# A change to a kernel

A Trainium2 kernel in raw Bass. Each change is traced through the code before it is run; then its result is given, and at the end why.

## The inputs

From the reference program:

~~~python
kernel_name = 'mk_seq_postln_d2_jaxref_r8_0b02cb'
~~~

The reference program's inputs, by name, type and shape:

~~~text
L0_attn_x: float32 [32, 256, 128]
L0_attn_W_in: float32 [256, 128]
L0_attn_conv_w: float32 [128, 4]
L0_attn_conv_b: float32 [128]
L0_attn_W_dt: float32 [128, 128]
L0_attn_b_dt: float32 [128]
L0_attn_A_log: float32 [128, 16]
L0_attn_Bp: float32 [128, 16]
L0_attn_Cp: float32 [128, 16]
L0_attn_Dp: float32 [128]
L0_attn_W_out: float32 [128, 128]
L0_ffn_w1_w: float32 [512, 128]
L0_ffn_w1_s: float32 [512]
L0_ffn_w2_w: float32 [512, 128]
L0_ffn_w2_s: float32 [512]
L0_ffn_h1_w: float32 [512, 512]
L0_ffn_h1_s: float32 [512]
L0_ffn_h2_w: float32 [512, 512]
L0_ffn_h2_s: float32 [512]
L0_ffn_w3_w: float32 [128, 512]
L0_ffn_w3_s: float32 [128]
L1_attn_Wq: float32 [128, 1024]
L1_attn_Wk: float32 [128, 1024]
L1_attn_Wv: float32 [128, 1024]
L1_attn_W_pre_th: float32 [16, 16]
L1_attn_W_post_th: float32 [16, 16]
L1_attn_mem_k: float32 [16, 4, 64]
L1_attn_mem_v: float32 [16, 4, 64]
L1_attn_head_scale_params: float32 [1, 16, 1, 1]
L1_attn_Wg: float32 [128, 1024]
L1_attn_bg: float32 [1024]
L1_attn_Wo: float32 [1024, 128]
L1_ffn_w1_w: float32 [512, 128]
L1_ffn_w1_s: float32 [512]
L1_ffn_w2_w: float32 [512, 128]
L1_ffn_w2_s: float32 [512]
L1_ffn_h1_w: float32 [512, 512]
L1_ffn_h1_s: float32 [512]
L1_ffn_h2_w: float32 [512, 512]
L1_ffn_h2_s: float32 [512]
L1_ffn_w3_w: float32 [128, 512]
L1_ffn_w3_s: float32 [128]
~~~

## The kernel

This version passes the check below. Parts that the changes do not touch are left out, as marked.

~~~python
from contextlib import ExitStack
import numpy as np
import concourse.bass as bass
from concourse import mybir
F32 = mybir.dt.float32
ALU = mybir.AluOpType
ACT = mybir.ActivationFunctionType
AXIS = mybir.AxisListType
P = 128
SEQS, SEQ = 32, 256
STATES, TAPS = 16, 4
HID = 512
# ... lines 13 to 15 left out
IC = INNER // P
# ... lines 17 to 41 left out
    def sem(self, name):
        return self.ctx.enter_context(self.nc.semaphore(name))
# ... lines 44 to 68 left out
class Norm:
# ... lines 70 to 88 left out
    def act_root(self, act, k):
        k += self.base
        act.wait_ge(self.varied, k + 1)
        act.activation(self.var[:], self.right[:, 0:2], ACT.Identity, bias=self.eps[:]).then_inc(self.lifted, 1)
# ... lines 93 to 186 left out
class WideNorm:
    def __init__(self, room, sems, name, bank, meanmat, eps):
        self.bank, self.meanmat, self.eps = bank, meanmat, eps
# ... lines 190 to 214 left out
    def act_log(self, act, k):
# ... lines 216 to 218 left out
        act.activation(self.t[:], self.bank[:, SEQ:2 * SEQ], ACT.Ln, bias=self.eps[:]).then_inc(self.root.logged, 1)
# ... lines 220 to 416 left out
        pool.wait_ge(self.k_squared, 4 * b + 2 * t + 2)
        pool.tensor_scalar(self.k_sq[t][:], self.k_sq[t][:], NORM_EPS ** 2, 1.0, ALU.max, ALU.mult).then_inc(self.k_clipped, 1)
    def k_step(self, pool, b, t):
        self.k_root.pool_step(pool, 2 * b + t, self.k_sq[t][:], self.rk[t][:], self.k_t[t][:])
    def first_square(self, act, t, f):
        act.wait_ge(self.k_made, 2 * t + f + 1)
        if t:
            act.wait_ge(self.k_squared, f + 1)
        act.activation(self.sq[:, f, :], self.FRONT[f][:], ACT.Square).then_inc(self.first_squared, 1)
    def first_sum(self, dve, t, f):
        dve.wait_ge(self.first_squared, 2 * t + f + 1)
        dve.tensor_reduce(self.k_sq[t][:, 8 * f:8 * f + 8], self.sq[:, f, :].rearrange("p (h d) -> p h d", d=DH), AXIS.X,
                          ALU.add).then_inc(self.k_squared, 1)
    def first_scale(self, dve, t):
        dve.wait_ge(self.k_root.stepped, Root.STEPS * (t + 1))
        for f in range(2):
            by_head = self.rk[t][:, 8 * f:8 * f + 8].unsqueeze(2).to_broadcast([P, 8, DH])
            dve.tensor_tensor(self.ktok[t][:, f * 512:(f + 1) * 512].rearrange("p (h d) -> p h d", d=DH),
                              self.FRONT[f][:].rearrange("p (h d) -> p h d", d=DH), by_head, ALU.mult).then_inc(self.k_scaled, 1)
    def q_step(self, pool, b):
        self.q_root.pool_step(pool, b, self.q_sq[:], self.rq[:], self.q_t[:])
    def q_clip(self, dve, b):
        dve.wait_ge(self.q_turned, b + 1)
        dve.tensor_scalar(self.q_sq[:], self.Q_TURN[:, 0:2 * HEADS], NORM_EPS ** 2, None, ALU.max).then_inc(self.q_clipped, 1)
class Shared:
    def __init__(self, nc, ctx, d):
        room = self.room = Room(nc, ctx)
        self.d = d
        self.bank = [ctx.enter_context(nc.psum_tensor(f"bank{i}", [P, 512], F32)) for i in range(8)]
        self.x_mid = nc.dram_tensor("x_mid", [P, SEQS * SEQ], F32).ap()
        self.scan_in, self.weights0_in, self.weights1_in = room.sem("scan_in"), room.sem("weights0_in"), room.sem("weights1_in")
        self.ident, self.meanmat = room.sb("w_ident", [P, P]), room.sb("w_meanmat", [P, P])
        self.wq, self.wk, self.wv, self.wg = (room.sb(n, [P, INNER]) for n in ("w_wq", "w_wk", "w_wv", "w_wg"))
        self.wo = room.sb("w_wo", [P, IC, P])
        self.esel, self.stack = room.sb("w_esel", [P, IC, 32]), room.sb("w_stack", [P, HEADS])
        self.cenmat, self.eps = room.sb("w_cenmat", [P, P]), room.sb("eps", [P, 1])
        self.mask = room.sb("w_mask", [P, 3, 2 * QG])
        self.hv = room.sb("w_hv", [P, 2 * IC])
        self.mk = room.sb("w_mk", [HEADS * MEM, 2 * DH])
        bank = self.bank
        self.f1 = Ffn(room, (bank[2], bank[7]))
        self.front = Front(self, room, room, (bank[0], bank[1], bank[5]))
        self.pre, self.post = room.sb("pre", [P, P]), room.sb("post", [P, P])
        self.hh, self.wo_mean, self.mkv = room.sb("hh", [P, 2 * IC]), room.sb("wo_mean", [P, IC]), room.sb("mkv", [KM, 4])
        self.mk_root = Root(room, "mk")
        self.mk_stage, self.memk_ready, self.wo_ready = room.sem("mk_stage"), room.sem("memk_ready"), room.sem("wo_ready")
        self.cleared, self.mixes_in, self.pre_ready = room.sem("cleared"), room.sem("mixes_in"), room.sem("pre_ready")
        self.mid_out = room.sems("mid_out", 2)
        self.mixed_end = [room.sem(f"mixer_{e}_end") for e in ("pe", "act", "dve", "pool")]
    def load_block1(self, queue):
        parts = {"wq": self.wq, "wk": self.wk, "wv": self.wv, "wg": self.wg, "wo": self.wo, "esel": self.esel,
                 "mask": self.mask, "hv": self.hv, "mk": self.mk, "stack": self.stack}
        for name, t in parts.items():
            queue.dma_start(t[:], self.d[name]).then_inc(self.weights1_in, 16)
        self.f1.load(queue, self.d, self.weights1_in)
    WEIGHTS1 = 16 * (10 + Ffn.LOADS + 1)
def mixer_phase(nc, sh, ctx):
    d, bank, ident = sh.d, sh.bank, sh.ident
    sems, room = sh.room, Room(nc, ctx)
    w_in, w_res, w_dt, w_out = (room.sb("w_" + n, [P, P]) for n in ("w_inT", "w_resT", "w_dtT", "w_out"))
    vec, ssm, cenmat, eps = room.sb("w_vec", [P, 7]), room.sb("w_ssm", [P, 3 * STATES]), sh.cenmat, sh.eps
    f1_rows = room.sb("w_f1rows", [P, 4, HID])
    FBANK = bank[0]
    f0 = sh.f0 = Feed(room, sems, bank[3:8])
    f1, front, mkv, mk_root = sh.f1, sh.front, sh.mkv, sh.mk_root
    SCAN0, WEIGHTS0 = 16 * 9, 16 * Feed.LOADS
    conv_b, b_dt, Dp = vec[:, 4:5], vec[:, 5:6], vec[:, 6:7]
    w_outc = room.sb("w_outc", [P, P])
    neg_a, bc = room.sb("neg_a", [P, STATES]), room.sb("bc", [P, STATES])
    NX, ND, NH = 4, 20, 4
    x_in = room.sbs("x_in", [P, SEQ], NX)
    xp, taps = room.sbs("xp", [P, 4 + SEQ], 2), room.sbs("taps", [P, SEQ], 2)
    xc, delta, dx, y = (room.sbs(n, [P, SEQ], 2) for n in ("xc", "delta", "dx", "y"))
    sres = room.sbs("sres", [P, SEQ], 3)
    va, e_, u, err, lu, rl = (room.sb("sp_" + n, [P, SEQ]) for n in ("va", "e", "u", "err", "lu", "rl"))
    dA, hs = room.sbs("dA", [P, SEQ], ND), room.sbs("hs", [P, SEQ], NH)
    z = room.sb("z", [P, SEQ])
    x_a, x_b = room.sbs("x_a", [P, SEQ], 3), room.sbs("x_b", [P, SEQ], 2)
    na = sh.na = WideNorm(room, sems, "na", bank[1], sh.meanmat, eps)
    nb = sh.nb = WideNorm(room, sems, "nb", bank[2], sh.meanmat, eps)
# ... lines 497 to 502 stand in the diff
    absed, rectified, exped, logged = (sems.sem(n) for n in ("absed", "rectified", "sp_exped", "sp_logged"))
    plus_made, erred, parted, dx_made = (sems.sem(n) for n in ("plus_made", "erred", "parted", "dx_made"))
    delta_made, y_begun = sems.sem("delta_made"), sems.sem("y_begun")
    decayed, scanned, summed, z_made = (sems.sem(n) for n in ("decayed", "scanned", "summed", "z_made"))
    PERIODS, FOLD, LATE = SEQS + 5, 4, 13
# ... lines 508 to 514 stand in the diff
    def seq(b):
        return 0 <= b < SEQS
    def sync(sp):
        for name, t in (("w_inT", w_in), ("ident", ident), ("vec", vec), ("ssm", ssm), ("w_resT", w_res), ("w_dtT", w_dt),
                        ("w_out", w_out), ("cenmat", cenmat), ("meanmat", sh.meanmat)):
            sp.dma_start(t[:], d[name]).then_inc(sh.scan_in, 16)
        for p in range(-1, PERIODS):
            for b in ([0, 1] if p == -1 else [p + 2]):
                if not seq(b):
                    continue
                if b >= NX:
                    sp.wait_ge(na.centred, b - NX + 1)
                sp.dma_start(x_in[b % NX][:], d["xT"][:, b * SEQ:(b + 1) * SEQ]).then_inc(x_loaded[b % NX], 16)
                if b == 0:
                    f0.load(sp, d, sh.weights0_in)
            if p == 1:
                sh.load_block1(sp)
                sp.dma_start(f1_rows[:], d["f1rows"]).then_inc(sh.weights1_in, 16)
            if p == 2:
                sp.wait_ge(sh.cleared, 1)
                for q in range(QG):
                    s = slice(q * HEADS, (q + 1) * HEADS)
                    sp.dma_start(sh.pre[s, s], d["preT"]).then_inc(sh.mixes_in, 16)
                    sp.dma_start(sh.post[s, s], d["postT"]).then_inc(sh.mixes_in, 16)
            if p == 8:
                sp.wait_ge(sh.mid_out[0], 16)
                sp.dma_start(front.xb[0][:, MEM:], sh.x_mid[:, 0:SEQ]).then_inc(front.x_loaded[0], 16)
            if seq(p - 5):
                b = p - 5
                sp.wait_ge(nb.normed, b + 1)
                sp.dma_start(sh.x_mid[:, b * SEQ:(b + 1) * SEQ], x_b[b % 2][:]).then_inc(sh.mid_out[b % 2], 16)
    def tensor(pe):
# ... lines 547 to 555 stand in the diff
        pe.wait_ge(out_ready, 1)
        for p in range(PERIODS):
            f, o, n, m, l = p, p - 2, p - 3, p - 4, p - 5
            if p == FOLD:
                pe.wait_ge(const_made, 3)
                for c in range(HC):
                    last = pe.matmul(bank[2][:, c * P:(c + 1) * P], f0.w["w3"][:, c * P:(c + 1) * P], f0.cen3[:], start=True,
                                     stop=True)
# ... lines 564 to 569 stand in the diff
                f0.pe_w1(pe, n, 1, x_a[n % 3][:])
            if p == MEM_KEYS:
                pe.wait_ge(rectified, SEQS)
                pe.wait_ge(sh.mk_stage, 4)
                pe.transpose(bank[0][:, 0:KM], sh.mk[:], ident[0:KM, 0:KM]).then_inc(sh.mk_stage, 1)
            if p == MEM_KEYS + 1:
                pe.wait_ge(sh.memk_ready, 2)
                f1.pe_fold(pe, bank[0])
            if p == KEYS_A:
                pe.wait_ge(f1.folded, 2)
                front.k_piece(pe, 0, 0, 0)
                front.k_piece(pe, 0, 0, 1)
            if p == LAST:
                front.q_piece(pe, 0, 0)
                front.q_piece(pe, 0, 1)
                front.k_turn(pe, 0, 1, 0)
            if seq(l):
                if l == 0:
                    pe.wait_ge(w3_ready, 1)
                if l:
                    pe.wait_ge(nb.normed, l)
                f0.pe_w3(pe, l, nb.bank).then_inc(nb.centred, 1)
            if p == LAST:
                front.k_turn(pe, 0, 1, 1)
            if p == KEYS_B:
                front.k_piece(pe, 0, 1, 0)
                front.k_piece(pe, 0, 1, 1)
            for k in range(HC):
                if seq(m):
                    f0.pe_h2(pe, m, k)
                if p == KEYS_B and k >= 2:
                    front.k_turn(pe, 0, 0, k - 2)
                if k == VAR_B and seq(l):
                    nb.pe_var(pe, l)
                if k == W2 and seq(n):
                    f0.pe_w2(pe, n, 0, x_a[n % 3][:])
                    f0.pe_w2(pe, n, 1, x_a[n % 3][:])
                if k == OUT_A and seq(o):
                    pe.wait_ge(z_made, o + 1)
                    if o:
                        pe.wait_ge(na.normed, o)
                    pe.matmul(na.bank[:, 0:SEQ], w_outc[:], z[:], start=True, stop=False)
# ... lines 612 to 621 stand in the diff
                    pe.wait_ge(f0.scaled, 4)
                if seq(n):
                    f0.pe_h1(pe, n, k)
        for c2 in range(2, IC // 2):
            front.q_sum(pe, 0, c2 - 2)
            front.q_piece(pe, 0, c2)
        front.q_sum(pe, 0, IC // 2 - 2)
        front.q_sum(pe, 0, IC // 2 - 1)
        front.q_turn(pe, 0)
        pe.wait_ge(nb.normed, SEQS)
        pe.sem_inc(sh.mixed_end[0], 1)
    def scalar(act):
        act.wait_ge(sh.scan_in, SCAN0)
        act.preload_act_table_set(EXP_LN)
        act.activation(neg_a[:], ssm[:, 0:STATES], ACT.Exp).then_inc(a_made, 1)
        act.wait_ge(const_made, 1)
        act.wait_ge(eps_set, 1)
        def decay(b, s):
            j = b * STATES + s
            if s == 0:
                act.wait_ge(delta_made, b + 1)
            if j >= ND:
                act.wait_ge(scanned, j - ND + 1)
            act.activation(dA[j % ND][:], delta[b % 2][:], ACT.Exp, scale=neg_a[:, s:s + 1]).then_inc(decayed, 1)
        def spread(g):
            act.wait_ge(projected, g + 1)
            if g >= 2:
                act.wait_ge(tapped, (TAPS - 1) * (g - 1))
            act.activation(xp[g % 2][:, 4:], FBANK[:, 0:SEQ], ACT.Copy)
            act.activation(taps[g % 2][:], FBANK[:, 0:SEQ], ACT.Copy, scale=vec[:, TAPS - 1:TAPS]).then_inc(conved, 1)
        spread(0)
        for p in range(PERIODS):
            f, s_, o, n, m, l = p, p - 1, p - 2, p - 3, p - 4, p - 5
            if seq(f) or seq(n):
                act.preload_act_table_set(SILU)
            if seq(f):
                act.wait_ge(tapped, (TAPS - 1) * (f + 1))
                if f >= 2:
                    act.wait_ge(dx_made, f - 1)
# ... lines 661 to 666 stand in the diff
                f0.act_silu(act, n, 1)
            act.preload_act_table_set(EXP_LN)
            if p == LAST:
                for c2 in range(2):
                    front.q_keep(act, 0, c2)
                front.k_keep(act, 0, 1, 0)
            if p == LAST:
                front.k_keep(act, 0, 1, 1)
            if p == MEM_SUM:
                act.wait_ge(sh.weights1_in, sh.WEIGHTS1)
                act.activation(front.sq[0:KM, 0, 0:DH], sh.mk[:, 0:DH], ACT.Square).then_inc(sh.mk_stage, 1)
            if p == MEM_SUM + 2:
                act.wait_ge(sh.mk_stage, 3)
                mk_root.act_guess(act, 0, mkv[:, 1:2], mkv[:, 3:4], mkv[:, 2:3])
            if p == MEM_KEYS + 1:
                act.wait_ge(f1.folded, 1)
                act.activation(f1.w3c[:].rearrange("p c n -> p (c n)"), bank[0][:], ACT.Copy).then_inc(f1.folded, 1)
            for s in range(STATES):
                if seq(s_):
                    decay(s_, s)
                if s == SPREAD and seq(p + 1):
# ... lines 688 to 697 stand in the diff
                        act.wait_ge(erred, f)
                    act.activation(e_[:], va[:], ACT.Exp, scale=-1.0).then_inc(exped, 1)
                if s == BEGIN and seq(f):
                    act.wait_ge(xc_made, f + 1)
                    if f >= 2:
                        act.wait_ge(z_made, f - 1)
                    act.activation(y[f % 2][:], xc[f % 2][:], ACT.Copy, scale=Dp).then_inc(y_begun, 1)
                if s == SQUARE_B and seq(l):
                    nb.act_square_added(act, l)
                if s == LOG_B and seq(l):
                    nb.act_log(act, l)
                if s == LOG_B + 1 and seq(l):
                    nb.act_guess(act, l)
                if s == LOG_B + 2 and seq(l):
                    nb.act_guess2(act, l)
                if s == SQUARE_A and seq(o):
                    na.act_square(act, o)
                if s == LOG_SP and seq(f):
                    act.wait_ge(plus_made, f + 1)
                    act.activation(lu[:], u[:], ACT.Ln).then_inc(logged, 1)
                if s == LOG_A and seq(o):
                    na.act_log(act, o)
                if s == LOG_A + 1 and seq(o):
                    na.act_guess(act, o)
                if s == LOG_A + 2 and seq(o):
                    na.act_guess2(act, o)
            if p == KEYS_A:
                for f in range(2):
                    front.first_square(act, 0, f)
                front.k_guess(act, 0, 0)
            if p == KEYS_B:
                for f in range(2):
                    front.first_square(act, 1, f)
                front.k_guess(act, 0, 1)
                for f in range(2):
                    front.k_keep(act, 0, 0, f)
            if seq(m):
                act.preload_act_table_set(GELU)
                f0.act_h2(act, m, 0, nb.centred)
                f0.act_h2(act, m, 1, nb.centred)
            if seq(n):
                if not seq(m):
                    act.preload_act_table_set(GELU)
                f0.act_h1(act, n, 0)
                f0.act_h1(act, n, 1)
        for c2 in range(2, IC // 2):
            front.q_keep(act, 0, c2)
        front.qn_keep(act, 0)
        front.q_guess(act, 0)
        act.wait_ge(nb.normed, SEQS)
        act.sem_inc(sh.mixed_end[1], 1)
    def vector(dve):
        dve.wait_ge(sh.scan_in, SCAN0)
        dve.wait_ge(a_made, 1)
        dve.tensor_scalar(neg_a[:], neg_a[:], -1.0, None, ALU.mult).then_inc(const_made, 1)
        dve.tensor_tensor(bc[:], ssm[:, STATES:2 * STATES], ssm[:, 2 * STATES:3 * STATES], ALU.mult).then_inc(const_made, 1)
        dve.wait_ge(out_folded, 1)
        dve.tensor_copy(w_outc[:], bank[1][:, 0:P]).then_inc(out_ready, 1)
        dve.wait_ge(const_made, 2)
        def tap(g, k):
            if k == 0:
                dve.wait_ge(conved, g + 1)
                if g < 2:
                    dve.wait_ge(padded, 1)
            else:
                dve.wait_ge(tapped, (TAPS - 1) * g + k)
            dve.scalar_tensor_tensor(out=taps[g % 2][:], in0=xp[g % 2][:, 1 + k:1 + k + SEQ], scalar=vec[:, k:k + 1],
                                     in1=taps[g % 2][:], op0=ALU.mult, op1=ALU.add).then_inc(tapped, 1)
        def scan(b, s):
            j = b * STATES + s
            if s == 0:
                dve.wait_ge(dx_made, b + 1)
            dve.wait_ge(decayed, j + 1)
            if j >= NH:
                dve.wait_ge(summed, j - NH + 1)
            dve.tensor_tensor_scan(hs[j % NH][:], dA[j % ND][:], dx[b % 2][:], 0.0, ALU.mult, ALU.add).then_inc(scanned, 1)
        def add_up(b, s):
            j = b * STATES + s
            dve.wait_ge(scanned, j + 1)
            if s == 0:
# ... lines 778 to 815 left out
        for p in range(PERIODS):
# ... lines 817 to 825 left out
            for t in range(STATES):
# ... lines 827 to 865 left out
                if t == PLUS + 2 and seq(f):
                    dve.wait_ge(erred, f + 1)
                    dve.wait_ge(rectified, f + 1)
                    dve.tensor_tensor(err[:], rl[:], err[:], ALU.subtract).then_inc(parted, 1)
# ... lines 870 to 893 left out
                if t == DELTA + 1 and seq(f):
# ... lines 895 to 898 left out
                    dve.tensor_tensor(dx[f % 2][:], delta[f % 2][:], xc[f % 2][:], ALU.mult).then_inc(dx_made, 1)
                for k in range(TAPS - 1):
                    if t == TAP_AT[k] and seq(p + 1):
# ... lines 902 to 930 left out
def attention_phase(nc, sh, ctx, out):
    d, bank, front = sh.d, sh.bank, sh.front
    sems, room = sh.room, Room(nc, ctx)
# ... lines 934 to 1096 left out
    def seq(b):
        return 0 <= b < SEQS
# ... lines 1099 to 1323 left out
    def scalar(act):
# ... lines 1325 to 1343 left out
        def exps(b, i, pair):
# ... lines 1345 to 1353 left out
            for j in (2 * pair, 2 * pair + 1):
                one = scores(b, QUAD[i][j])
                act.activation(one, one, ACT.Exp, bias=peak[k % 2][:, j:j + 1], accum_out=total[k % 4][:, j:j + 1]).then_inc(e_made, 1)
# ... lines 1357 to 1403 left out
        def g_keep(b, c2):
            act.wait_ge(g_made, IC // 2 * b + c2 + 1)
            for c in range(2):
                cc = 2 * c2 + c
                last = act.activation(gate[:, cc, :], FRONT[c2 % 2][:, c * SEQ:(c + 1) * SEQ], ACT.Tanh,
                                      bias=hh[:, IC + cc:IC + cc + 1], scale=0.5)
# ... lines 1410 to 1757 left out
def lay_out(i):
# ... lines 1759 to 1761 left out
    w_in = np.asarray(i["L0_attn_W_in"])
    a["w_inT"], a["w_resT"] = as_is(w_in[:P].T), as_is(w_in[P:].T)
# ... lines 1764 to 1813 left out
~~~

## The check

Each version is built for the chip and then run in the instruction-level simulator with its race detector on. The run must end, and the outputs must be finite and agree with the reference within bounds. A version can fail by a data race, a semaphore race, a deadlock, NaN or inf, wrong values, a read of memory that it has not written, or a refusal by the build. The simulator fills memory that was never written with NaN and refuses most reads of bytes that still belong to an earlier tile.

## Change 1, to the kernel above

~~~diff
--- before.py
+++ after.py
@@ -497,6 +497,7 @@
     nb.cen, nb.added = room.sb("nb_cen", [P, SEQ]), sems.sem("nb_added")
     x_loaded = sems.sems("x_loaded", NX)
     eps_set, padded, projected, tapped = (sems.sem(n) for n in ("eps_set", "padded", "projected", "tapped"))
+    res_made = sems.sem("res_made")
     out_folded, out_ready, w3_folded, w3_ready = (sems.sem(n) for n in ("out_folded", "out_ready", "w3_folded", "w3_ready"))
     a_made, const_made = sems.sem("a_made"), sems.sem("const_made")
     conved, xc_made, sres_made, dt_made = (sems.sem(n) for n in ("conved", "xc_made", "sres_made", "dt_made"))
@@ -508,7 +509,7 @@
     ABS, BEGIN, LOG_B, SQUARE_A, LOG_SP, LOG_A = 7, 8, 1, 6, 9, 9
     Z, PLUS, MISS_B, GATE, MISS_A, DELTA = 1, 7, 2, 1, 10, 12
     VAR_B, DT, W2, OUT_A, VAR_A = 0, 0, 0, 2, 0
-    PROJECT, SPREAD, TAP_AT = 1, 12, (13, 14, 15)
+    SPREAD, TAP_AT = 5, (6, 7, 8)
     MEM_SUM, MEM_KEYS, KEYS_A, KEYS_B, LAST = 10, SEQS, SEQS + 2, SEQS + 3, SEQS + 4
     SUMS, SCALE_A, SCALE_B = 4, 7, 12
     ADD_B, SQUARE_B = 0, 0
@@ -547,9 +548,8 @@
         def project(g):
             pe.wait_ge(x_loaded[g % NX], 16 * (g // NX + 1))
             if g:
-                pe.wait_ge(rectified, g)
-            pe.matmul(FBANK[:, 0:SEQ], w_in[:], x_in[g % NX][:], start=True, stop=True)
-            pe.matmul(FBANK[:, SEQ:2 * SEQ], w_res[:], x_in[g % NX][:], start=True, stop=True).then_inc(projected, 1)
+                pe.wait_ge(conved, g)
+            pe.matmul(FBANK[:, 0:SEQ], w_in[:], x_in[g % NX][:], start=True, stop=True).then_inc(projected, 1)
         pe.wait_ge(sh.scan_in, SCAN0)
         project(0)
         pe.matmul(bank[1][:, 0:P], w_out[:], cenmat[:], start=True, stop=True).then_inc(out_folded, 1)
@@ -564,6 +564,11 @@
                 last.then_inc(w3_folded, 1)
             if n == 0:
                 pe.wait_ge(f0.scaled, 2)
+            if seq(f):
+                pe.wait_ge(conved, f + 1)
+                if f:
+                    pe.wait_ge(rectified, f)
+                pe.matmul(FBANK[:, SEQ:2 * SEQ], w_res[:], x_in[f % NX][:], start=True, stop=True).then_inc(res_made, 1)
             if seq(n):
                 pe.wait_ge(na.normed, n + 1)
                 f0.pe_w1(pe, n, 0, x_a[n % 3][:])
@@ -612,10 +617,10 @@
                     pe.matmul(na.bank[:, 0:SEQ], cenmat[:], x_in[o % NX][:], start=False, stop=True).then_inc(na.centred, 1)
                 if k == DT and seq(f):
                     pe.wait_ge(sres_made, f + 1)
-                    pe.matmul(FBANK[:, 0:SEQ], w_dt[:], xc[f % 2][:], start=True, stop=True).then_inc(dt_made, 1)
+                    if seq(f + 1):
+                        project(f + 1)
+                    pe.matmul(FBANK[:, SEQ:2 * SEQ], w_dt[:], xc[f % 2][:], start=True, stop=True).then_inc(dt_made, 1)
             for k in range(HC):
-                if k == PROJECT and seq(p + 1):
-                    project(p + 1)
                 if k == VAR_A and seq(o):
                     na.pe_var(pe, o)
                 if n == 0 and k == 0:
@@ -661,6 +666,7 @@
                 if f >= 3:
                     act.wait_ge(z_made, f - 2)
                 act.activation(xc[f % 2][:], taps[f % 2][:], ACT.Silu, bias=conv_b).then_inc(xc_made, 1)
+                act.wait_ge(res_made, f + 1)
                 act.activation(sres[f % 3][:], FBANK[:, SEQ:2 * SEQ], ACT.Silu).then_inc(sres_made, 1)
             if seq(n):
                 f0.act_silu(act, n, 0)
@@ -688,10 +694,10 @@
                     spread(p + 1)
                 if s == ABS and seq(f):
                     act.wait_ge(dt_made, f + 1)
-                    act.activation(va[:], FBANK[:, 0:SEQ], ACT.Abs, bias=b_dt).then_inc(absed, 1)
+                    act.activation(va[:], FBANK[:, SEQ:2 * SEQ], ACT.Abs, bias=b_dt).then_inc(absed, 1)
                     if f:
                         act.wait_ge(delta_made, f)
-                    act.activation(rl[:], FBANK[:, 0:SEQ], ACT.Relu, bias=b_dt).then_inc(rectified, 1)
+                    act.activation(rl[:], FBANK[:, SEQ:2 * SEQ], ACT.Relu, bias=b_dt).then_inc(rectified, 1)
                 if s == ABS + 1 and seq(f):
                     act.wait_ge(absed, f + 1)
                     if f:
~~~

### Trace

**Step 1. Hunks in order.**
- h1: new semaphore `res_made`.
- h2: `SPREAD` 12→5, `TAP_AT` (13,14,15)→(6,7,8), `PROJECT` dropped.
- h3: `project(g)` waits `conved >= g` instead of `rectified >= g`, writes only `FBANK[:, 0:SEQ]`, and increments `projected` there.
- h4: a new matmul at the top of the period writes `FBANK[:, SEQ:2*SEQ]` after `conved >= f+1` and `rectified >= f`, incrementing `res_made`.
- h5: at `DT`, `project(f+1)` precedes the `w_dt` matmul, whose target moves to the upper half; the old call at `PROJECT` goes.
- h6: ACT waits `res_made >= f+1` before the `sres` Silu.
- h7: Abs and Relu read the upper half.

`FBANK` is `bank[0]`. Each half is 256 fp32 columns, 1 KiB, and both halves share one 2 KiB bank.

**Step 2. Counts of the new semaphore.** `res_made` rises once for each f = 0..31, and ACT waits for f+1. Only PE increments it. f = 0 needs 1, f = 15 needs 16, f = 31 needs 32, and all match. `projected` gets 1 from `project(0)` and then one per `project(f+1)` while `seq(f + 1)`, so 32 in all. `spread(g)` waits g+1, the last being 32. The counts agree.

**Step 3. First trips, lower half.** `project(0)` writes 0:256 and `spread(0)` waits `projected >= 1`. It reads the half twice on ACT, and the second read raises `conved` to 1. At p=0 PE waits `conved >= 1`, so the res matmul cannot meet the reads of `spread(0)`. It raises `res_made` to 1. ACT computes `sres[0]` and raises `sres_made` to 1. PE waits for that at `DT`, then runs `project(1)`, where `conved >= 1` already holds. The lower bytes are therefore free before being overwritten.

**Step 4. Upper half.** Its order is res(f), Silu, `w_dt`(f), Abs and Relu, res(f+1). The closing lines are `act.wait_ge(res_made, f + 1)`, `pe.wait_ge(sres_made, f + 1)`, `act.wait_ge(dt_made, f + 1)`, and at the next top `pe.wait_ge(rectified, f)` with the new f. At p=15 the last demands `rectified >= 15`, which is Relu of f=14. Bytes in this half are sound. Each product is its own `start=True, stop=True` group, so clearing the bank's written bits loses no partial sum.

**Step 5. Bank access around Abs and Relu.** Could `project(f+1)` write while ACT reads the other half? Before it, PE has passed `rectified >= f` and `sres_made >= f+1`. Abs(f) needs `dt_made >= f+1`, which follows the projection on PE. The Trainium skill states that matmuls start and complete in program order, so Abs(f) comes after both. No overlap there.

**Step 6. Bank access around spread.** Could `spread(f+1)` read the lower half while `w_dt`(f) writes the upper half? PE's new sequence is:

`pe.wait_ge(sres_made, f + 1)`
`project(f + 1)` with `.then_inc(projected, 1)`
`pe.matmul(FBANK[:, SEQ:2 * SEQ], w_dt[:], xc[f % 2][:], ...)`, incrementing `dt_made`.

ACT's `spread(f+1)` waits for `projected >= f+2` and `tapped`, then reads `FBANK[:, 0:SEQ]`. The increment fires when the projection completes, with the `w_dt` matmul still ahead or streaming. ACT's wait on `dt_made >= f+1` stands at `s == ABS`, that is s=7, after `SPREAD` at s=5.

**Step 7. Does another ACT line order them?** At p=0, f=0: ACT finishes `sres[0]` and skips `f0.act_silu` because n=-3. It switches table set, has no decays since `seq(-1)` is false, and reaches s=5. It waits `projected >= 2`, which PE satisfies before `w_dt`(0) finishes. `tapped` is not waited for, since g=1. Nothing names `dt_made`. In the other direction, `w_dt`(0) does not wait for `conved >= 2`; the only wait on that value is at the top of p=1. The two are unordered both ways.

At p=15 there are decays (14, 0..5), waiting on `delta_made >= 15` and `scanned`. These come from period-14 work or from scans of block 14, none dependent on `w_dt`(15). `tapped >= 3*15 = 45` covers taps through g=14, again no help. The last such pair is p=30 with `spread(31)`. At p=31 there is no projection and no spread.

**Step 8. Is that a hazard?** The Trainium skill's PSUM page says a TensorE write and a ScalarE read of one bank and quadrant at the same time collide even at disjoint columns, and that the guard must be by bank and quadrant. Both accesses cover all 128 partitions of bank 0. Previously `projected` came from the later of two matmuls and `w_dt` preceded both, so no PE write to the bank followed the signal until `rectified`. That protection is gone. The decays may hide it in time from p=1 on, but they order nothing.

**Step 9. Deadlock.** ACT now needs `res_made` early in p. PE gives it after `f0.scaled >= 2` at p=3 and `const_made >= 3` at p=4. Those waits already stood before `pe_w1`, whose result feeds `f0.act_silu` ahead of the same period's decays, so they did not depend on those decays before either. At s=5 ACT needs PE's `DT` (k=0), behind `nb.pe_var`, which follows ACT's s=0 square. Abs at s=7 already needed the same place. Some producers on DVE are left out, but no printed cycle appears.

**Step 10. Other storage.** `x_in[f % NX]` is read at period f, before `na.centred` for f at period f+2 allows the reload. `spread(g)` overwrites `xp[g % 2]` after `tapped >= 3(g-1)`, and `taps[g % 2]` after block g-2's Silu, for which ACT itself has waited with `xc_made >= g-1` at `BEGIN` of period g-2. Taps at t=6..8 wait `conved >= p+2`. At p=32 the transpose into bank 0 follows `rectified >= 32`, and the last res and `w_dt` are earlier on PE. All operands are legal: SBUF inputs, fp32 PSUM output of 256 columns.

**Step 11. Weighing.** Bytes, counts and progress hold. The one fault is `w_dt`(f) in bank 0 unordered with `spread(f+1)` in bank 0, first possible at p=0. The forecast is a PSUM bank conflict reported as a data race. The remaining doubt is that the byte ranges are disjoint and the overlap may be narrow in time.

Verdict before the run: it fails with a data race (chance of passing: 27 in 100).

### Result

The version failed with a data race.

~~~text
PsumBankConflict: PSUM bank conflict (core 0): Activation READ(bank0) and the earlier PE WRITE(bank0) both use PSUM bank 0, partitions 0-31, and nothing orders them: the earlier instruction is PE instruction #5 and engine Activation is only synchronized with PE instructions through #4.
Prior Instruction I-60 :  PE Matmult out=[dt.float32@bank0_set+256:[[512, 128], [1, 256]]] in=[dt.float32@xc0_set:[[256, 128], [1, 256]], dt.float32@w_w_dtT_set:[[128, 128], [1, 128]]] start_tensor_calc=True stop_tensor_calc=True tile_size=(128, 128) tile_position=(0, 0)  update:S[dt_made]++1
Current Instruction I-2440 : ACT Activation wait:S[projected]>=2 out=[dt.float32@xp1_set+4:[[260, 128], [1, 256]]] in=[dt.float32@bank0_set:[[512, 128], [1, 256]], 0, 1, 0] func=ActivationFunctionType.Copy 
~~~

## Trying a fix

Steps 6 and 7 found this fault: the ACT read I-2440, in `spread(1)`, waits only `projected >= 2`, reached by PE #4, while the `w_dt` matmul I-60, PE #5, still writes bank 0. Issuing `w_dt` before `project(f + 1)` makes that same count cover both writes.

~~~diff
--- before.py
+++ after.py
@@ -618,7 +618,7 @@
                 if k == DT and seq(f):
                     pe.wait_ge(sres_made, f + 1)
+                    pe.matmul(FBANK[:, SEQ:2 * SEQ], w_dt[:], xc[f % 2][:], start=True, stop=True).then_inc(dt_made, 1)
                     if seq(f + 1):
                         project(f + 1)
-                    pe.matmul(FBANK[:, SEQ:2 * SEQ], w_dt[:], xc[f % 2][:], start=True, stop=True).then_inc(dt_made, 1)
             for k in range(HC):
                 if k == VAR_A and seq(o):
~~~

`projected >= f + 2` now follows both matmuls, so `spread(f + 1)` is ordered after `w_dt`. The new risk is Abs(f) reading bank 0 during `project(f + 1)`, since `dt_made` rises first. ACT runs `spread(f + 1)` at s=5, behind `projected`, before Abs at s=7, so that pair is ordered too; f=31 has no later projection. No count changes. Left-out DVE lines leave some doubt about progress with the earlier taps. Chance of passing: 88 in 100.

The patched version passed the check.

The run confirms that the two accesses are now ordered and that no further fault stops the check; the patched version was not run on a chip. The patch cures the fault. It gives up issuing `project(f + 1)` ahead of `w_dt`, so `spread` can no longer overlap that matmul, an overlap the bank rule forbids. The separate `res_made` matmul and the early `SPREAD` and `TAP_AT` stay.

## Why change 1 failed

The deciding rule is stated by the Trainium skill's PSUM page: accesses are guarded by bank and 32-partition quadrant, not by address. Before the change `w_dt` stood ahead of the projection, and PE's next write to the bank, the following `w_dt`, was held by `sres_made`, which ACT raises after `spread`. The page reports `PSUM_COLLISION` and wrong read data for a TensorE write against a ScalarE read, so a chip would be harmed when the two overlap in time (not run).

The trace in hindsight. The forecast was right. Step 6 decided it, with step 8 for the bank rule.

Step 7 is false in "or from scans of block 14": at p = 15, s = 5, j = 229, so `scanned >= 210`, whose last scan is index 209, block 13. Step 7 is also false in "the only wait on that value is at the top of p=1": `project(2)`, at `DT` of p = 1, waits for `conved >= 2` as well. Both waits come after `w_dt`(0), so the conclusion stands. Step 8 is false in "no PE write to the bank followed the signal until `rectified`": in the earlier kernel the next write was `w_dt`, held by `sres_made`, which follows `spread` on ACT.

Step 5 holds for the failing version. In the patched version `dt_made` rises before the projection, and Abs is kept after it by the `projected` wait in `spread`, which ACT passes first.

Step 9 leaned on left-out DVE lines and helper bodies. The result settles step 11's doubt: the checker objects although the columns are disjoint. The patched version ran to its end with the early `SPREAD` and `TAP_AT`, which bears out step 9 on progress for that order of matmuls.

To carry over. When matmuls that share a PSUM bank are reordered, check whether the semaphore that releases a reader or writer on another engine now fires before a later matmul into any column of that bank in the same 32-partition quadrant. Such a pair needs an order in one direction or the other, even if the columns are disjoint.
